# A change to a kernel

A Trainium2 kernel in raw Bass. Each change is traced through the code before it is run; then its result is given, and at the end why.

## The inputs

From the reference program:

~~~python
kernel_name = 'mk_flamingo_gated_d1_seqx_r4_84b567'
~~~

The reference program's inputs, by name, type and shape:

~~~text
x: float32 [32, 256, 256]
ctx_1024: float32 [32, 77, 256]
mask_BxS2_ik0: int32 [32, 77]
g_xattn: float32 [1]
g_ffn: float32 [1]
L0_xattn_Wq: float32 [256, 256]
L0_xattn_bq: float32 [256]
L0_xattn_Wk: float32 [256, 256]
L0_xattn_bk: float32 [256]
L0_xattn_Wv: float32 [256, 256]
L0_xattn_bv: float32 [256]
L0_xattn_Wfc: float32 [256, 256]
L0_xattn_bfc: float32 [256]
L0_ffn_gate_kernel: float32 [256, 8]
L0_ffn_w0_kernel: float32 [8, 256, 512]
L0_ffn_w1_kernel: float32 [8, 256, 512]
L0_ffn_wo_kernel: float32 [8, 512, 256]
~~~

## The kernel

This version passes the check below. Parts that the changes do not touch are left out, as marked.

~~~python
from contextlib import ExitStack
import concourse.bass as bass
from concourse import mybir
F32 = mybir.dt.float32
BF16 = mybir.dt.bfloat16
F32R = mybir.dt.float32r
I32 = mybir.dt.int32
U32 = mybir.dt.uint32
ALU = mybir.AluOpType
ACT = mybir.ActivationFunctionType
AX_X = mybir.AxisListType.X
P = 128
EPS = 1e-5
MASKED = -1e10
TOP_K = 2
ROW = 2
def flamingo_gated_layer(nc, x, ctx_in, mask, g_xattn, g_ffn, Wq, bq, Wk, bk, Wv, bv, Wfc, bfc,
                         gate_kernel, w0, w1, wo, out):
    B, S, D = x.shape
    K2 = ctx_in.shape[1]
    HD = 16
    H = D // HD
    QT = S // P
    NT = B * QT
    DC = D // P
    E, _, F = w0.shape
    FC = F // P
    scale = float(HD) ** -0.5
# ... lines 29 to 36 left out
    HK = H * K2
    CH = -(-HK // P)
# ... lines 39 to 41 left out
    REGION = NT + 1
    MOE_T = NT * TOP_K + E
    SPARE = MOE_T - NT * TOP_K + 1
    RW = D + ROW
    routed = nc.dram_tensor("routed_rows", [(E * REGION + SPARE) * P, RW], F32, kind="Internal").ap()
# ... lines 47 to 54 left out
    split_w = nc.dram_tensor("split_weights", [NQ, P, 2 * QW], F32, kind="Internal").ap()
    with ExitStack() as ctx, ExitStack() as attention:
        memory = ctx
        def sb(name, shape, dt=F32):
            return memory.enter_context(nc.sbuf_tensor(name, shape, dt))
        def ps(name, shape, dt=F32):
            return ctx.enter_context(nc.psum_tensor(name, shape, dt))
        def sem(name):
            return ctx.enter_context(nc.semaphore(name))
# ... lines 64 to 71 left out
        etT = sb("etT", [P, 2, 2, DC, P], F32R)
        hgT = sb("hgT", [P, 2, FC, P], F32R)
        memory = attention
# ... lines 75 to 82 stand in the diff
        gates = sb("gates", [P, 2])
        tanhg = sb("tanhg", [P, 2])
        upper = sb("upper", [P, P], BF16)
# ... lines 86 to 93 left out
        head_i = sb("head_i", [P, CH, H], I32)
        head_f = sb("head_f", [P, CH, H])
        head_lt = sb("head_lt", [P, CH, H])
        head_of = sb("head_of", [P, CH, 3])
        token_id = sb("token_id", [P, NT])
        token_i = sb("token_i", [P, NT], I32)
# ... lines 100 to 105 stand in the diff
        xb = sb("xb", [P, 2, QT, D])
# ... lines 107 to 113 stand in the diff
        qT = sb("qT", [P, 2, 2, DC, S], F32R)
        kT = sb("kT", [P, DC, K2])
# ... lines 116 to 119 left out
        vbd = sb("vbd", [P, 2, CH, 3, VW])
        prob = sb("prob", [P, 2, CH * P])
        probT = sb("probT", [P, CH, P])
# ... lines 123 to 129 stand in the diff
        ve1 = sb("ve1", [P, QT])
        rs1 = sb("rs1", [P, QT])
        neg1 = sb("neg1", [P, QT])
        shift1 = sb("shift1", [P, QT])
        st2 = sb("st2", [P, 6])
# ... lines 135 to 140 stand in the diff
        top = sb("top", [P, 8])
        topi = sb("topi", [P, 8], U32)
# ... lines 143 to 146 left out
        egap = sb("egap", [P, 1])
        wsum = sb("wsum", [P, 1])
        wrec = sb("wrec", [P, 1])
# ... lines 150 to 154 left out
        base_i = sb("base_i", [P, E], I32)
# ... lines 156 to 173 left out
        banks4 = ps("banks4", [P, 4, 512])
        psS, psK, psY = banks4[:, 0:3], banks4[:, 3], banks4[:, 3, D:2 * D]
        psT = ps("psT", [P, 512])
        psG = ps("psG", [P, 512])
        psA = ps("psA", [P, 512])
        psB = ps("psB", [P, 512])
        raw_in, const_in, mask_in, gates_in = sem("raw_in"), sem("const_in"), sem("mask_in"), sem("gates_in")
        raw_w, w_lo, w_hi, split_out, w_in = sem("raw_w"), sem("w_lo"), sem("w_hi"), sem("split_out"), sem("w_in")
        gate_in, moe_in, x_in, ctx_in_s = sem("gate_in"), sem("moe_in"), [sem("x_in0"), sem("x_in1")], [sem("ctx_in0"), sem("ctx_in1")]
        x1_out, pad_out, scattered = [sem("x1_out0"), sem("x1_out1")], sem("pad_out"), [sem(f"scattered{j}") for j in range(4)]
        iota_done, ident_done, dv_const, sel_done = sem("iota_done"), sem("ident_done"), sem("dv_const"), sem("sel_done")
        wT_ps, wT_sb, tanh_done, valid_done = sem("wT_ps"), sem("wT_sb"), sem("tanh_done"), sem("valid_done")
        stat1, mvar1, eps1, rstd1, xn_done = sem("stat1"), sem("mvar1"), sem("eps1"), sem("rstd1"), sem("xn_done")
# ... lines 187 to 194 stand in the diff
        oT_ps, oT_sb, y_ps, x1_done = sem("oT_ps"), sem("oT_sb"), sem("y_ps"), sem("x1_done")
        stat2, mvar2, eps2, rstd2, xn2_done = sem("stat2"), sem("mvar2"), sem("eps2"), sem("rstd2"), sem("xn2_done")
        n2T_ps, n2T_sb, g_ps, r_ps = sem("n2T_ps"), sem("n2T_sb"), sem("g_ps"), sem("r_ps")
        l_cp, l_max, l_idx, l_idf, l_oh, l_any, gap_done = (
            sem(n) for n in ("l_cp", "l_max", "l_idx", "l_idf", "l_oh", "l_any", "gap_done"))
        egap_done, w_sum, w_rec, w_one, w_done = (sem(n) for n in ("egap_done", "w_sum", "w_rec", "w_one", "w_done"))
        pos_done, base_done, pick_done, slotf_done, slot_done = (
            sem(n) for n in ("pos_done", "base_done", "pick_done", "slotf_done", "slot_done"))
        row_copy, row_id = sem("row_copy"), sem("row_id")
        passed = {e.engine: sem(f"passed{n}") for n, e in enumerate((nc.sync, nc.gpsimd, nc.vector))}
        tab, tab_done = sem("tab"), sem("tab_done")
        et_in, etT_ps, etT_hi, etT_lo, h0_ps, h1_ps = [sem("et_in0"), sem("et_in1")], sem("etT_ps"), sem("etT_hi"), sem("etT_lo"), sem("h0_ps"), sem("h1_ps")
        hs_done, hg_done, hgT_ps, hgT_hi, hgT_lo, ey_ps, ey_done, eid_done, added = (
            sem(n) for n in ("hs_done", "hg_done", "hgT_ps", "hgT_hi", "hgT_lo", "ey_ps", "ey_done", "eid_done", "added"))
        CONST_LOADS = 1 + 3 * 2
        N_IOTA, N_SEL = 8, 3
        UNR = 2
        LOOPS = B // UNR
        PEELED = 2
        def batches(eng, body):
# ... lines 215 to 219 left out
            for u in range(UNR):
                body(B - UNR + u, u, LOOPS - 1)
        def tiles(eng, body, n=MOE_T, unroll=4):
            for u in range(unroll):
                body(u, u, 0)
            with eng.Fori(1, n // unroll - 1) as it:
# ... lines 226 to 229 left out
        def known(v, least):
            return not isinstance(v, int) or v >= least
        def below(v, end):
            return not isinstance(v, int) or v < end
        def after(eng, *waits):
            for done, v in waits:
                eng.wait_ge(done, v)
            if waits:
                eng.sem_inc(passed[eng.engine], 1)
        block = ctx.enter_context(nc.Block())
        @block.sync
        def _(sp):
            def load_batch(b, u):
                sp.dma_start(xb[:, u], x_t[b] if isinstance(b, int) else x_t[bass.ds(b, 1)].rearrange("o p t d -> p (o t) d")).then_inc(x_in[u], 16)
                sp.dma_start(cb[:, u], ctx_in[b] if isinstance(b, int) else ctx_in[bass.ds(b, 1)].rearrange("o k d -> k (o d)")).then_inc(ctx_in_s[u], 16)
            sp.dma_start(xb[:, 0], x_t[0]).then_inc(x_in[0], 16)
            sp.dma_start(cb[:, 0], ctx_in[0]).then_inc(ctx_in_s[0], 16)
            for n, w in enumerate((Wk, Wq, Wv, Wfc)):
                sp.dma_start(raw[:, n], w.rearrange("(c p) d -> p c d", p=P)).then_inc(raw_in, 16)
            load_batch(1, 1)
            sp.dma_start(mask_sb, mask.rearrange("b k -> (b k)").rearrange("(o n) -> o n", o=1).to_broadcast([P, B * K2])).then_inc(mask_in, 16)
            sp.dma_start(gate_sb[:], gate_kernel.rearrange("(c p) e -> p c e", p=P)).then_inc(gate_in, 16)
            sp.wait_ge(dv_const, 1)
            sp.dma_start(out[NT * P:NT * P + P, :], pad_rows[:, 0:D]).then_inc(pad_out, 16)
            def load_piece(q):
                for n, w in enumerate((w0, w1)):
                    rows_ = w.rearrange("e k f -> (e k) f")
                    sp.dma_start(w_raw[:, n], rows_[bass.ds(q * P, P), :]).then_inc(raw_w, 16)
                rows_ = wo.rearrange("e k d -> (e k) d")
                src = rows_[bass.ds(q * 2 * P, 2 * P), :].rearrange("(o p) d -> p o d", o=2)
                sp.dma_start(w_raw[:, 2].rearrange("p (o d) -> p o d", o=2), src).then_inc(raw_w, 16)
            def store_piece(q):
                sp.wait_ge(w_lo, FR * (q + 1))
                dst = split_w[q] if isinstance(q, int) else split_w[bass.ds(q, 1)].rearrange("o p n -> p (o n)")
                sp.dma_start(dst, w_part[:].rearrange("p s r f -> p (s r f)").bitcast(F32)).then_inc(split_out, 16)
            def fetch_piece(q):
                if q:
                    sp.wait_ge(w_in, 16 * q)
                sp.dma_start(w_all[:, q].rearrange("p s r f -> p (s r f)").bitcast(F32), split_w[q]).then_inc(w_in, 16)
            load_piece(0)
            def store_x1(i, slot_):
                sp.wait_ge(x1_done, i + 1)
                dst = out[i * P:(i + 1) * P, :] if isinstance(i, int) else out[bass.ds(i * P, P), :]
                sp.dma_start(dst, x1[:, slot_]).then_inc(x1_out[slot_], 16)
            def batch(b, u, n):
                if below(b, B - 2):
                    after(sp, (xn_done, QT * (b + 1)))
                    after(sp, (xg_done, QT * (b + 1)))
                    after(sp, (ctxT_ps, b + 1))
# ... lines 279 to 282 left out
                if not below(b, B - UNR):
                    sp.wait_ge(split_out, 16 * (LOOPS - 1))
                    for q in range(u * DC, (u + 1) * DC):
                        fetch_piece(q)
                if u == 1:
                    store_piece(n)
                    if below(b, B - 1):
                        load_piece(n + 1)
            batches(sp, batch)
            store_x1(NT - 1, 1)
            sp.wait_ge(tab_done, 1)
            for done in scattered:
                sp.wait_ge(done, 32 * NT // 4)
            for e in range(E):
                r = sp.value_load(base_i[0:1, e:e + 1], min_val=e * REGION * P, max_val=e * REGION * P + NT * P)
                sp.dma_start(routed[bass.ds(r, P), :], pad_rows[:]).then_inc(pad_out, 16)
            for s in range(SPARE):
                t0 = (E * REGION + s) * P
                sp.dma_start(routed[t0:t0 + P, :], pad_rows[:]).then_inc(pad_out, 16)
            sp.wait_ge(pad_out, 16 * (1 + E + SPARE))
            for done in x1_out:
                sp.wait_ge(done, 16 * B)
            sp.wait_ge(split_out, 16 * NQ)
            for q in range(EARLY, NQ):
                fetch_piece(q)
        @block.gpsimd
        def _(gp):
# ... lines 310 to 312 left out
            with nc.allow_non_contiguous_dma(reason="biases, one word a partition"):
                for n, v in enumerate((bq, bk, bv)):
                    for a in range(DC):
                        gp.dma_start(bias[:, n, a:a + 1], v[a * P:(a + 1) * P].rearrange("(q o) -> q o", o=1)).then_inc(const_in, 16)
            gp.iota(head_i[:], [[P, CH], [-K2, H]], base=0, channel_multiplier=1).then_inc(iota_done, 1)
# ... lines 318 to 329 left out
            def rstd_1(b):
                after(gp, (mvar1, QT * (b + 1)))
                gp.tensor_scalar(ve1[:], mv1[:, :, 1], EPS, 1.0, ALU.add, ALU.mult).then_inc(eps1, 1)
                gp.tensor_scalar(neg1[:], mv1[:, :, 0], 0.0, -1.0, ALU.add, ALU.mult).then_inc(eps1, 1)
# ... lines 334 to 336 left out
                gp.tensor_tensor(rs1[:], ve1[:], half_neg[:], ALU.pow).then_inc(neg1_done, 1)
                gp.wait_ge(neg1_done, b + 1)
                gp.tensor_tensor(shift1[:], neg1[:], rs1[:], ALU.mult).then_inc(rstd1, 1)
            def spread_keys(b, u):
                after(gp, *([(s_ps, QT * (b - 1))] if known(b, 2) else []))
                gp.tensor_copy(mrow[:, u], masked[:, bass.ds(b * K2, K2)]).then_inc(mrow_done, 1)
                gp.wait_ge(k_sb, b + 1)
                for a, c in ((a, c) for a in range(2) for c in range(DC)):
                    gp.tensor_tensor(kbd[:, u, a, c], kT2[:, a, c].bitcast(F32).rearrange("p (o k) -> p o k", o=1).to_broadcast([P, HC, K2]),
                                     own[:].rearrange("p (h o) -> p h o", o=1).to_broadcast([P, HC, K2]), ALU.mult).then_inc(kbd_done, 1)
            def residual(b, u, n):
# ... lines 348 to 350 left out
                for t in range(QT):
                    gp.tensor_tensor(xg[:, u, t], xb[:, u, t], bfc_rows[:], ALU.add).then_inc(xg_done, 1)
            gp.wait_ge(dv_const, 2)
            rstd_1(0)
            rstd_1(1)
            spread_keys(0, 0)
            residual(0, 0, 0)
# ... lines 358 to 368 stand in the diff
                    gp.indirect_dma_start(out=routed, out_offset=bass.IndirectOffsetOnAxis(ap=slot[:, u4, k:k + 1], axis=0),
                                          in_=rows[:, u4, k, :], in_offset=None).then_inc(scattered[u4], 16)
            def split_low(q, r):
                after(gp, (w_hi, FR * q + r + 1))
                gp.tensor_tensor(w_part[:, 1, r], w_raw[:, r], w_part[:, 0, r].bitcast(F32), ALU.subtract).then_inc(w_lo, 1)
            def batch(b, u, n):
                more, more2 = below(b, B - 1), below(b, B - 2)
                for t in range(QT):
                    i = b * QT + t
                    u4 = u * QT + t
                    if t == 0 and more:
                        spread_keys(b + 1, 1 - u)
                    if known(i, 4):
                        scatter(i - 4, u4)
                    if t == 1 and more:
                        residual(b + 1, 1 - u, n + u)
                    if t == 0 and more2:
# ... lines 386 to 391 stand in the diff
                        split_low(n, u4)
            batches(gp, batch)
# ... lines 394 to 400 stand in the diff
                    after(gp, (etT_ps, t - 1), (eid_done, 2 * (t - 1)))
                r = gp.value_load(tblk_i[0:1, bass.ds(t, 1)], min_val=0, max_val=E * REGION + SPARE - 1)
                gp.dma_start(et[:, u % 2], routed[bass.ds(r * P, P), :]).then_inc(et_in[u % 2], 16)
            def add_rows(t, u):
                after(gp, (ey_done, t + 1), (eid_done, 2 * (t + 1)), *([(added, 16 * t)] if known(t, 1) else []))
                gp.indirect_dma_start(out=out, out_offset=bass.IndirectOffsetOnAxis(ap=eid[:, u:u + 1], axis=0),
                                      in_=ey[:, u % 2, :], in_offset=None, compute_op=ALU.add).then_inc(added, 16)
            gp.wait_ge(tab_done, 1)
            for done in x1_out:
                gp.wait_ge(done, 16 * B)
            gp.wait_ge(pad_out, 16 * (1 + E + SPARE))
            load_rows(0, 0)
            load_rows(1, 1)
            def tile(t, u, q):
                if known(t, 2):
                    add_rows(t - 2, (u - 2) % 4)
# ... lines 417 to 421 left out
            gp.wait_ge(added, 16 * MOE_T)
        @block.scalar
# ... lines 424 to 432 stand in the diff
                if known(b, 1):
                    act.wait_ge(v_nat, b)
                act.copy(ctxT[:].rearrange("p c k -> p (c k)"), psK[:, 0:DC * K2]).then_inc(ctxT_sb, 1)
            def norm_1(b, u):
                act.wait_ge(rstd1, b + 1)
                if known(b, 1):
                    act.wait_ge(xT_ps, b)
                for t in range(QT):
# ... lines 441 to 447 stand in the diff
                    act.activation(qT[:, u, 0, a], psA[:, a * S:(a + 1) * S], ACT.Identity, bias=bias[:, 0, a:a + 1]).then_inc(q_sb, 1)
            def t_evac(i, g):
# ... lines 450 to 452 left out
                    act.wait_ge(o_ps, i)
                act.copy(probT[:, c0:c1].rearrange("p c q -> p (c q)"), psT[:, 0:(c1 - c0) * P]).then_inc(t_sb, 1)
# ... lines 455 to 470 stand in the diff
                    act.wait_ge(split_out, 16 * q)
                act.copy(w_part[:, 0, r], w_raw[:, r]).then_inc(w_hi, 1)
            def copy_row(i, u4):
                act.wait_ge(xn2_done, i + 1)
                act.copy(rows[:, u4, 1, 0:D], rows[:, u4, 0, 0:D]).then_inc(row_copy, 1)
            def v_first(b):
                act.wait_ge(v_nat, b + 1)
                act.copy(vparts[:, 0], psA[0:K2, 0:D]).then_inc(v_part, 1)
# ... lines 479 to 487 left out
            def batch(b, u, n):
                more, more2 = below(b, B - 1), below(b, B - 2)
                for t in range(QT):
                    i = b * QT + t
                    u4 = u * QT + t
                    t_evac(i, 0)
# ... lines 494 to 499 stand in the diff
                        q_evac(b + 1, 1 - u)
                    t_evac(i, 2)
                    if t == 0 or more:
                        exp_scores(i + 1, 1 - t)
                    if t == 1 and more2:
                        norm_1(b + 2, u)
# ... lines 506 to 511 stand in the diff
                        x_evac(b + 2)
                    if t == 0 and more:
                        v_first(b + 1)
                    if t == 0 and more2:
                        ctx_evac(b + 2)
# ... lines 517 to 527 stand in the diff
                act.copy(etT[:, u % 2, 0].rearrange("p c q -> p (c q)"), psG[:, 0:D]).then_inc(etT_hi, 1)
            def silu(t, u):
                act.wait_ge(h0_ps, t + 1)
                if known(t, 1):
                    act.wait_ge(hgT_ps, t)
                act.activation(hs[:], banks4[:, u % 2], ACT.Silu).then_inc(hs_done, 1)
            def g_evac(t):
# ... lines 535 to 537 left out
                act.copy(hgT[:, 0].rearrange("p c q -> p (c q)"), psT[:]).then_inc(hgT_hi, 1)
            def y_evac(t, u):
# ... lines 540 to 542 left out
                act.activation(ey[:, u % 2], psB[:, 0:D], ACT.Copy, scale=ewt[:, u:u + 1]).then_inc(ey_done, 1)
# ... lines 544 to 554 left out
            y_evac(MOE_T - 1, 3)
        @block.vector
# ... lines 557 to 562 stand in the diff
            dve.memset(one_e[:], 1.0).then_inc(valid_done, 1)
            dve.wait_ge(iota_done, N_IOTA)
            dve.tensor_copy(pad_rows[:, D:D + 1], pad_i[:]).then_inc(valid_done, 1)
            dve.tensor_copy(token_id[:], token_i[:]).then_inc(valid_done, 1)
            dve.tensor_copy(expert_f[:], expert_i[:]).then_inc(valid_done, 1)
# ... lines 568 to 585 stand in the diff
            dve.tensor_scalar(valid[:], mask_sb, 0, None, ALU.not_equal).then_inc(valid_done, 1)
            dve.tensor_scalar(masked[:], mask_sb, 0, MASKED / scale, ALU.is_equal, ALU.mult).then_inc(valid_done, 1)
# ... lines 588 to 598 stand in the diff
                if known(b, 1):
                    dve.wait_ge(rstd1, b)
                for t in range(QT):
                    dve.bn_stats(st1[:, t], xb[:, u, t]).then_inc(stat1, 1)
# ... lines 603 to 621 stand in the diff
                    dve.wait_ge(kbd_done, 2 * DC * b)
                for a in range(DC):
                    dve.scalar_tensor_tensor(out=kT[:, a], in0=psK[:, a * K2:(a + 1) * K2], scalar=bias[:, 1, a:a + 1],
                                             in1=valid[:, bass.ds(b * K2, K2)], op0=ALU.add, op1=ALU.mult).then_inc(k_raw, 1)
                dve.wait_ge(k_raw, DC * (b + 1))
                dve.tensor_copy(kT2[:, 0], kT[:]).then_inc(k_hi, 1)
                dve.wait_ge(k_hi, b + 1)
                dve.tensor_tensor(kT2[:, 1], kT[:], kT2[:, 0].bitcast(F32), ALU.subtract).then_inc(k_sb, 1)
                dve.wait_ge(k_sb, b + 1)
            def v_split(b):
                dve.wait_ge(v_part, 3 * b + 1)
                dve.tensor_tensor(vrest[:], psA[0:K2, 0:D], vparts[:, 0], ALU.subtract).then_inc(v_rest, 1)
# ... lines 634 to 636 left out
                dve.tensor_tensor(vparts[:, 2], vrest[:], vparts[:, 1], ALU.subtract).then_inc(v_part, 1)
            def v_evac(b, u):
                dve.wait_ge(v_ps, b + 1)
                dve.tensor_tensor(vbd[:, u, :, :, 0:HD].rearrange("p c h d -> p (c h) d"),
                                  psA[:, 0:CH * 3 * HD].rearrange("p (n d) -> p n d", d=HD),
                                  head_of[:].rearrange("p c (h o) -> p (c h) o", o=1).to_broadcast([P, CH * 3, HD]), ALU.mult).then_inc(v_sb, 1)
            def softmax_shift(i, t):
# ... lines 644 to 650 left out
                for sv, h0, n, k in parts:
                    dve.tensor_tensor(prob[:, t, h0 * K2:(h0 + n * k) * K2].rearrange("p (n h k) -> p n h k", n=n, k=K2), sv,
                                      mx[:, t, h0:h0 + n * k].rearrange("p (n h o) -> p n h o", n=n, o=1).to_broadcast([P, n, k, K2]),
                                      ALU.subtract).then_inc(s_sub, 1)
            def o_norm(i):
                dve.wait_ge(o_ps, i + 1)
                ov = psB[:, 0:H * VW].rearrange("p (h d) -> p h d", d=VW)
                dve.reciprocal(rden[:], ov[:, :, HD]).then_inc(o_rec, 1)
                dve.wait_ge(o_rec, i + 1)
                dve.tensor_tensor(on[:].rearrange("p (h d) -> p h d", d=HD), ov[:, :, 0:HD],
                                  rden[:].rearrange("p (h o) -> p h o", o=1).to_broadcast([P, H, HD]), ALU.mult).then_inc(o_sb, 1)
            def residual_1(i, u, t, b):
                dve.wait_ge(y_ps, i + 1)
# ... lines 664 to 683 stand in the diff
                dve.max_index(topi[:], top[:], logit[:]).then_inc(l_idx, 1)
                if known(i, 1):
                    dve.wait_ge(egap_done, i)
                dve.tensor_tensor(gap[:], top[:, 1:2], top[:, 0:1], ALU.subtract).then_inc(gap_done, 1)
                dve.wait_ge(l_idx, i + 1)
# ... lines 689 to 692 left out
                dve.tensor_tensor(chosen_any[:], chosen[:, 0], chosen[:, 1], ALU.add).then_inc(l_any, 1)
            def free_rows(i):
                dve.wait_ge(r_ps, i + 1)
                dve.tensor_tensor(pos[:], psG[:, D + E:D + 2 * E], base[:], ALU.add).then_inc(pos_done, 1)
# ... lines 697 to 737 stand in the diff
                        k_evac(b + 1)
                    if t == 0 or more:
# ... lines 740 to 747 stand in the diff
                        stats_1(b + 2, u, n + 1)
                    o_norm(i)
# ... lines 750 to 752 left out
                        residual_1(i - 1, u if t else 1 - u, 1 - t, b if t else b - 1)
                    if known(i, 3):
# ... lines 755 to 772 stand in the diff
            steps = [0]
            def step(m):
                m.then_inc(tab, 1)
                steps[0] += 1
                dve.wait_ge(tab, steps[0])
            step(dve.tensor_copy(base_i[:], base[:]))
            step(dve.tensor_tensor(cnt_f[:], base[:], region0[:], ALU.subtract))
            step(dve.tensor_scalar(cnt_f[:], cnt_f[:], float(P - 1), None, ALU.add))
# ... lines 781 to 783 left out
            step(dve.tensor_tensor_scan(tend[:], one_e[:], nt_f[:], 0.0, ALU.mult, ALU.add))
            step(dve.tensor_scalar(skip[:], nt_f[:], -1.0, float(REGION), ALU.mult, ALU.add))
            step(dve.tensor_tensor(past[:], tile_f[:].rearrange("p (t o) -> p t o", o=1).to_broadcast([P, MOE_T, E]),
                                   tend[:].rearrange("p (o e) -> p o e", o=1).to_broadcast([P, MOE_T, E]), ALU.is_ge))
            step(dve.tensor_reduce(texp[:], past[:], AX_X, ALU.add))
# ... lines 789 to 794 left out
            dve.engine_nop().then_inc(tab_done, 1)
            def glu(t, u):
                dve.wait_ge(h1_ps, t + 1)
                dve.wait_ge(hs_done, t + 1)
                dve.tensor_tensor(hs[:], banks4[:, 2 + u % 2], hs[:], ALU.mult).then_inc(hg_done, 1)
            def g_low(t):
                dve.wait_ge(hgT_hi, t + 1)
                dve.tensor_tensor(hgT[:, 1].rearrange("p c q -> p (c q)"), psT[:], hgT[:, 0].rearrange("p c q -> p (c q)").bitcast(F32),
                                  ALU.subtract).then_inc(hgT_lo, 1)
            def e_low(t, u):
                dve.wait_ge(etT_hi, t + 1)
                dve.tensor_tensor(etT[:, u % 2, 1].rearrange("p c q -> p (c q)"), psG[:, 0:D],
                                  etT[:, u % 2, 0].rearrange("p c q -> p (c q)").bitcast(F32), ALU.subtract).then_inc(etT_lo, 1)
# ... lines 808 to 821 left out
        def _(pe):
            pe.wait_ge(ident_done, 2)
            pe.wait_ge(raw_in, 16 * 4)
            for n in range(4):
                for c in range(DC):
                    for o in range(DC):
# ... lines 828 to 834 stand in the diff
                    pe.wait_ge(k_raw, DC * b)
                for c in range(DC):
                    m = pe.transpose(psK[:, c * K2:(c + 1) * K2], cb[:, u, c * P:(c + 1) * P], ident[0:K2, 0:K2])
                m.then_inc(ctxT_ps, 1)
            def keys(b):
                pe.wait_ge(ctxT_sb, b + 1)
                for a in range(2):
                    for c in range(DC):
                        m = pe.matmul(psK[:, a * K2:(a + 1) * K2], wT["wk"][:, c, a * P:(a + 1) * P], ctxT[:, c], start=(c == 0), stop=(c == DC - 1))
                m.then_inc(k_ps, 1)
            def x_T(b):
# ... lines 846 to 848 left out
                for c in range(DC):
                    for t in range(QT):
                        m = pe.transpose(psA[:, c * S + t * P:c * S + (t + 1) * P], xn[:, t, c * P:(c + 1) * P], ident[:])
# ... lines 852 to 861 stand in the diff
                for c in range(DC):
                    m = pe.matmul(psA[0:K2, 0:D], ctxT[:, c], wT["wv"][:, c], start=(c == 0), stop=(c == DC - 1))
                m.then_inc(v_nat, 1)
            def flatten_values(b):
                pe.wait_ge(v_part, 3 * (b + 1))
                for j in range(CH):
                    s = P * j % K2
                    h = first_head[j]
                    for n in range(3):
                        m = pe.matmul(psA[:, j * 3 * HD:(j + 1) * 3 * HD], pick_key[:, s:s + P], vparts[:, n, h * HD:(h + 3) * HD], start=(n == 0), stop=(n == 2))
                m.then_inc(v_ps, 1)
            def scores(i, u, t, b):
                pe.wait_ge(q_lo, DC * (b + 1))
# ... lines 875 to 896 left out
            def attend(i, u, b, g):
# ... lines 898 to 902 left out
                for c in range(*T_GROUPS[g]):
                    h = first_head[c]
                    m = pe.matmul(psB[:, h * VW:(h + 3) * VW], probT[:, c], vbd[:, u, c].rearrange("p h d -> p (h d)"),
                                  start=(c == 0), stop=(c == CH - 1), skip_group_check=True)
                if g == 2:
                    m.then_inc(o_ps, 1)
            def o_T(i):
# ... lines 910 to 912 left out
                for c in range(DC):
                    m = pe.transpose(psY[:, c * P:(c + 1) * P], on[:, c * P:(c + 1) * P], ident[:])
# ... lines 915 to 923 stand in the diff
                if known(i, 1):
                    pe.wait_ge(base_done, i)
                for c in range(DC):
                    m = pe.transpose(psG[:, c * P:(c + 1) * P], rows[:, u4, 0, c * P:(c + 1) * P], ident[:])
                m.then_inc(n2T_ps, 1)
            def gate(i):
                pe.wait_ge(n2T_sb, i + 1)
                for c in range(DC):
                    m = pe.matmul(psG[:, D:D + E], xn2T[:, c], gate_sb[:, c], start=(c == 0), stop=(c == DC - 1))
                m.then_inc(g_ps, 1)
            def rank(i):
                pe.wait_ge(l_any, i + 1)
# ... lines 936 to 942 stand in the diff
            x_T(0)
            keys(0)
# ... lines 945 to 952 left out
            def batch(b, u, n):
                more, more2 = below(b, B - 1), below(b, B - 2)
                for t in range(QT):
                    i = b * QT + t
                    u4 = u * QT + t
# ... lines 958 to 960 left out
                    if t == 0:
                        if more:
                            pe.wait_ge(k_raw, DC * (b + 2))
# ... lines 964 to 1071 left out
def kernel(**inputs):
# ... lines 1073 to 1082 left out
    B, S, D = inputs["x"].shape
# ... lines 1084 to 1087 left out
~~~

## The check

Each version is built for the chip and then run in the instruction-level simulator with its race detector on. The run must end, and the outputs must be finite and agree with the reference within bounds. A version can fail by a data race, a semaphore race, a deadlock, NaN or inf, wrong values, a read of memory that it has not written, or a refusal by the build. The simulator fills memory that was never written with NaN and refuses most reads of bytes that still belong to an earlier tile.

## Change 1, to the kernel above

~~~diff
--- before.py
+++ after.py
@@ -75,8 +75,7 @@
         sb("early_weights", [P, EARLY * 2 * QW])
         w_raw = sb("w_raw", [P, FR, F])
         w_part = sb("w_part", [P, 2, FR, F], F32R)
-        wT = {n: sb(f"{n}T", [P, DC, D]) for n in ("wk", "wv")}
-        wT2 = {n: sb(f"{n}T", [P, 2, DC, D], F32R) for n in ("wq", "wfc")}
+        wT = {n: sb(f"{n}T", [P, DC, D]) for n in ("wk", "wq", "wv", "wfc")}
         gate_sb = sb("gate_sb", [P, DC, E])
         bias = sb("bias", [P, 3, DC])
         bfc_rows = sb("bfc_rows", [P, D])
@@ -100,6 +99,7 @@
         expert_i = sb("expert_i", [P, 2, E], I32)
         expert_f = sb("expert_f", [P, 2, E])
         half_neg = sb("half_neg", [P, 2])
+        neg_one = sb("neg_one", [P, 1])
         region0 = sb("region0", [P, E])
         pad_rows = sb("pad_rows", [P, RW])
         pad_i = sb("pad_i", [P, 1], I32)
@@ -107,7 +107,7 @@
         xg = sb("xg", [P, 2, QT, D])
         cb = sb("cb", [K2, 2, D])
         xn = sb("xn", [P, QT, D])
-        xnT = sb("xnT", [P, 2, DC, S], F32R)
+        xnT = sb("xnT", [P, DC, S])
         ctxT = sb("ctxT", [P, DC, K2])
         vparts = sb("vparts", [K2, 3, D], BF16)
         vrest = sb("vrest", [K2, D])
@@ -123,7 +123,7 @@
         mx = sb("mx", [P, 2, H])
         rden = sb("rden", [P, H])
         on = sb("on", [P, D])
-        onT = sb("onT", [P, 2, DC, P], F32R)
+        onT = sb("onT", [P, DC, P])
         x1 = sb("x1", [P, 2, D])
         st1 = sb("st1", [P, QT, 6])
         mv1 = sb("mv1", [P, QT, 2])
@@ -135,6 +135,8 @@
         mv2 = sb("mv2", [P, 2])
         ve2 = sb("ve2", [P, 1])
         rs2 = sb("rs2", [P, 1])
+        neg2 = sb("neg2", [P, 1])
+        shift2 = sb("shift2", [P, 1])
         rows = sb("rows", [P, 4, TOP_K, RW])
         xn2T = sb("xn2T", [P, DC, P])
         logit = sb("logit", [P, E])
@@ -187,8 +189,8 @@
         xg_done, kbd_done, mrow_done = sem("xg_done"), sem("kbd_done"), sem("mrow_done")
         ctxT_ps, ctxT_sb, xT_ps, xT_sb = sem("ctxT_ps"), sem("ctxT_sb"), sem("xT_ps"), sem("xT_sb")
         k_ps, k_sb, q_ps, q_sb, v_ps, v_sb = (sem(n) for n in ("k_ps", "k_sb", "q_ps", "q_sb", "v_ps", "v_sb"))
-        wT_lo, xT_lo, q_lo, k_raw, k_hi, oT_lo = (sem(n) for n in ("wT_lo", "xT_lo", "q_lo", "k_raw", "k_hi", "oT_lo"))
-        neg1_done = sem("neg1_done")
+        q_lo, k_raw, k_hi = sem("q_lo"), sem("k_raw"), sem("k_hi")
+        neg1_done, neg2_done = sem("neg1_done"), sem("neg2_done")
         v_nat, v_part, v_rest = sem("v_nat"), sem("v_part"), sem("v_rest")
         s_ps, s_max, s_sub, p_done = sem("s_ps"), sem("s_max"), sem("s_sub"), sem("p_done")
         t_ps, t_sb, o_ps, o_rec, o_sb = sem("t_ps"), sem("t_sb"), sem("o_ps"), sem("o_rec"), sem("o_sb")
@@ -358,11 +360,25 @@
             def rstd_2(i):
                 after(gp, (mvar2, i + 1))
                 gp.tensor_scalar(ve2[:], mv2[:, 1:2], EPS, 1.0, ALU.add, ALU.mult).then_inc(eps2, 1)
-                gp.wait_ge(eps2, i + 1)
-                gp.tensor_tensor(rs2[:], ve2[:], half_neg[:, 0:1], ALU.pow).then_inc(rstd2, 1)
+                gp.tensor_scalar(neg2[:], mv2[:, 0:1], 0.0, -1.0, ALU.add, ALU.mult).then_inc(eps2, 1)
+                if known(i, 1):
+                    gp.wait_ge(xn2_done, i)
+                gp.wait_ge(eps2, 2 * (i + 1))
+                gp.tensor_tensor(rs2[:], ve2[:], half_neg[:, 0:1], ALU.pow).then_inc(neg2_done, 1)
+                gp.wait_ge(neg2_done, i + 1)
+                gp.tensor_tensor(shift2[:], neg2[:], rs2[:], ALU.mult).then_inc(rstd2, 1)
             def number_rows(i, u4):
                 after(gp, (xn2_done, i + 1))
                 gp.tensor_copy(rows[:, u4, :, D], token_id[:, bass.ds(i, 1)].to_broadcast([P, TOP_K])).then_inc(row_id, 1)
+            def weigh(i, u4):
+                after(gp, (egap_done, i + 1))
+                gp.tensor_scalar(wsum[:], egap[:], 1.0, 1.0, ALU.add, ALU.mult).then_inc(w_sum, 1)
+                gp.wait_ge(w_sum, i + 1)
+                gp.tensor_tensor(wrec[:], wsum[:], neg_one[:], ALU.pow).then_inc(w_rec, 1)
+                gp.wait_ge(w_rec, i + 1)
+                gp.tensor_tensor(rows[:, u4, 0, D + 1:D + 2], wrec[:], tanhg[:, 1:2], ALU.mult).then_inc(w_one, 1)
+                gp.wait_ge(w_one, i + 1)
+                gp.tensor_tensor(rows[:, u4, 1, D + 1:D + 2], rows[:, u4, 0, D + 1:D + 2], egap[:], ALU.mult).then_inc(w_done, 1)
             def scatter(i, u4):
                 after(gp, (slot_done, i + 1), (w_done, i + 1), (row_copy, i + 1), (row_id, i + 1))
                 for k in range(TOP_K):
@@ -386,6 +402,8 @@
                         rstd_1(b + 2)
                     if known(i, 2):
                         number_rows(i - 2, (u4 - 2) % 4)
+                    if known(i, 3):
+                        weigh(i - 3, (u4 - 3) % 4)
                     if known(i, 1):
                         rstd_2(i - 1)
                     if u4 < FR:
@@ -394,7 +412,9 @@
             number_rows(NT - 2, 2)
             rstd_2(NT - 1)
             number_rows(NT - 1, 3)
-            for i in range(NT - 4, NT):
+            scatter(NT - 4, 0)
+            for i in range(NT - 3, NT):
+                weigh(i, i % 4)
                 scatter(i, i % 4)
             def load_rows(t, u):
                 if known(t, 2):
@@ -424,9 +444,9 @@
         def _(act):
             act.wait_ge(gates_in, 32)
             act.activation(tanhg[:], gates[:], ACT.Tanh).then_inc(tanh_done, 1)
-            for n, dst in enumerate((wT["wk"][:], wT2["wq"][:, 0], wT["wv"][:], wT2["wfc"][:, 0])):
+            for n, name in enumerate(wT):
                 act.wait_ge(wT_ps, n + 1)
-                act.copy(dst.rearrange("p c d -> p (c d)"), banks4[:, n]).then_inc(wT_sb, 1)
+                act.copy(wT[name][:].rearrange("p c d -> p (c d)"), banks4[:, n]).then_inc(wT_sb, 1)
             act.wait_ge(const_in, 16 * CONST_LOADS)
             def ctx_evac(b):
                 act.wait_ge(ctxT_ps, b + 1)
@@ -441,7 +461,7 @@
                     act.activation(xn[:, t], xb[:, u, t], ACT.Identity, bias=shift1[:, t:t + 1], scale=rs1[:, t:t + 1]).then_inc(xn_done, 1)
             def x_evac(b):
                 act.wait_ge(xT_ps, b + 1)
-                act.copy(xnT[:, 0].rearrange("p c s -> p (c s)"), psA[:]).then_inc(xT_sb, 1)
+                act.copy(xnT[:].rearrange("p c s -> p (c s)"), psA[:]).then_inc(xT_sb, 1)
             def q_evac(b, u):
                 act.wait_ge(q_ps, b + 1)
                 for a in range(DC):
@@ -455,16 +475,28 @@
             def exp_scores(i, t):
                 act.wait_ge(s_sub, 2 * (i + 1))
                 act.activation(prob[:, t, 0:HK], prob[:, t, 0:HK], ACT.Exp, scale=scale).then_inc(p_done, 1)
+            def norm_2(i, t, u4, n):
+                act.wait_ge(rstd2, i + 1)
+                if known(n, 1):
+                    act.wait_ge(scattered[u4], 32 * n)
+                act.activation(rows[:, u4, 0, 0:D], x1[:, t], ACT.Identity, bias=shift2[:], scale=rs2[:]).then_inc(xn2_done, 1)
             def n2_evac(i):
                 act.wait_ge(n2T_ps, i + 1)
                 act.copy(xn2T[:].rearrange("p c q -> p (c q)"), psG[:, 0:D]).then_inc(n2T_sb, 1)
+            def l_evac(i):
+                act.wait_ge(g_ps, i + 1)
+                if known(i, 1):
+                    act.wait_ge(l_idx, i)
+                act.copy(logit[:], psG[:, D:D + E]).then_inc(l_cp, 1)
             def exp_gap(i):
                 act.wait_ge(gap_done, i + 1)
+                if known(i, 1):
+                    act.wait_ge(w_done, i)
                 act.activation(egap[:], gap[:], ACT.Exp).then_inc(egap_done, 1)
             def o_evac(i):
                 act.wait_ge(oT_ps, i + 1)
                 for c in range(DC):
-                    act.activation(onT[:, 0, c], psY[:, c * P:(c + 1) * P], ACT.Identity, bias=bias[:, 2, c:c + 1]).then_inc(oT_sb, 1)
+                    act.activation(onT[:, c], psY[:, c * P:(c + 1) * P], ACT.Identity, bias=bias[:, 2, c:c + 1]).then_inc(oT_sb, 1)
             def split_high(q, r):
                 act.wait_ge(raw_w, 16 * 3 * (q + 1))
                 if known(q, 1):
@@ -494,6 +526,8 @@
                     if known(i, 1):
                         o_evac(i - 1)
                     t_evac(i, 1)
+                    if known(i, 2):
+                        norm_2(i - 2, t, (u4 - 2) % 4, n if u4 >= 2 else n - 1)
                     if known(i, 3):
                         exp_gap(i - 3)
                     if t == 0 and more:
@@ -506,6 +540,8 @@
                     if known(i, 2):
                         n2_evac(i - 2)
                         copy_row(i - 2, (u4 - 2) % 4)
+                    if known(i, 2):
+                        l_evac(i - 2)
                     if u4 < FR:
                         split_high(n, u4)
                     if t == 1 and more2:
@@ -517,11 +553,15 @@
             batches(act, batch)
             o_evac(NT - 1)
             exp_gap(NT - 3)
+            norm_2(NT - 2, 0, 2, LOOPS - 1)
             n2_evac(NT - 2)
             copy_row(NT - 2, 2)
+            l_evac(NT - 2)
             exp_gap(NT - 2)
+            norm_2(NT - 1, 1, 3, LOOPS - 1)
             n2_evac(NT - 1)
             copy_row(NT - 1, 3)
+            l_evac(NT - 1)
             exp_gap(NT - 1)
             def e_evac(t, u):
                 act.wait_ge(etT_ps, t + 1)
@@ -557,6 +597,7 @@
         def _(dve):
             dve.memset(pad_rows[:, 0:D], 0.0).then_inc(dv_const, 1)
             dve.memset(pad_rows[:, D + 1:D + 2], 0.0).then_inc(valid_done, 1)
+            dve.memset(neg_one[:], -1.0).then_inc(valid_done, 1)
             dve.memset(half_neg[:], -0.5).then_inc(valid_done, 1)
             dve.memset(ones[:], 1.0).then_inc(valid_done, 1)
             dve.memset(share[:], 1.0 / P).then_inc(valid_done, 1)
@@ -568,18 +609,18 @@
             dve.tensor_copy(tile_f[:], tile_i[:]).then_inc(valid_done, 1)
             dve.tensor_copy(head_f[:], head_i[:]).then_inc(valid_done, 1)
             dve.tensor_copy(own_f[:], own_i[:]).then_inc(valid_done, 1)
-            dve.wait_ge(valid_done, 11)
+            dve.wait_ge(valid_done, 12)
             dve.tensor_scalar(head_lt[:], head_f[:], K2 - 0.5, None, ALU.is_lt).then_inc(valid_done, 1)
             dve.tensor_scalar(own_lt[:], own_f[:], HD - 0.5, None, ALU.is_lt).then_inc(valid_done, 1)
             dve.tensor_scalar(region0[:], expert_f[:, 0], float(REGION * P), None, ALU.mult).then_inc(valid_done, 1)
             dve.tensor_scalar(base[:], expert_f[:, 0], float(REGION * P), None, ALU.mult).then_inc(valid_done, 1)
-            dve.wait_ge(valid_done, 15)
+            dve.wait_ge(valid_done, 16)
             dve.scalar_tensor_tensor(out=own[:], in0=own_f[:], scalar=-0.5, in1=own_lt[:], op0=ALU.is_gt, op1=ALU.mult).then_inc(valid_done, 1)
             dve.scalar_tensor_tensor(out=head_f[:], in0=head_f[:], scalar=-0.5, in1=head_lt[:], op0=ALU.is_gt, op1=ALU.mult).then_inc(valid_done, 1)
-            dve.wait_ge(valid_done, 17)
+            dve.wait_ge(valid_done, 18)
             for c in range(CH):
                 dve.tensor_copy(head_of[:, c], head_f[:, c, first_head[c]:first_head[c] + 3]).then_inc(valid_done, 1)
-            dve.wait_ge(valid_done, 17 + CH)
+            dve.wait_ge(valid_done, 18 + CH)
             for u in range(2):
                 dve.tensor_copy(vbd[:, u, :, :, HD], head_of[:]).then_inc(valid_done, 1)
             dve.wait_ge(mask_in, 16)
@@ -588,11 +629,11 @@
             dve.wait_ge(const_in, 16 * CONST_LOADS)
             dve.wait_ge(tanh_done, 1)
             dve.tensor_scalar(bfc_rows[:], bfc_rows[:], tanhg[:, 0:1], None, ALU.mult).then_inc(valid_done, 1)
-            dve.wait_ge(valid_done, 22 + CH)
+            dve.wait_ge(valid_done, 23 + CH)
             dve.memset(prob[:, :, HK:CH * P], 0.0).then_inc(valid_done, 1)
             dve.wait_ge(ident_done, 2)
             dve.tensor_copy(pick_key[:].rearrange("p (o k) -> p o k", o=3), ident[0:K2, 0:K2].rearrange("p (o k) -> p o k", o=1).to_broadcast([K2, 3, K2])).then_inc(valid_done, 1)
-            dve.wait_ge(valid_done, 24 + CH)
+            dve.wait_ge(valid_done, 25 + CH)
             dve.engine_nop().then_inc(dv_const, 1)
             def stats_1(b, u, n):
                 dve.wait_ge(x_in[u], 16 * (n + 1))
@@ -603,19 +644,12 @@
                 after(dve, (stat1, QT * (b + 1)))
                 for t in range(QT):
                     dve.bn_aggr(mv1[:, t], st1[:, t]).then_inc(mvar1, 1)
-            def x_low(b):
-                dve.wait_ge(xT_sb, b + 1)
-                dve.tensor_tensor(xnT[:, 1].rearrange("p c s -> p (c s)"), psA[:], xnT[:, 0].rearrange("p c s -> p (c s)").bitcast(F32), ALU.subtract).then_inc(xT_lo, 1)
             def biased_low(dst, ps_part, bias_part, high):
                 return dve.scalar_tensor_tensor(out=dst, in0=ps_part, scalar=bias_part, in1=high.bitcast(F32), op0=ALU.add, op1=ALU.subtract)
             def q_low(b, u):
                 dve.wait_ge(q_sb, DC * (b + 1))
                 for a in range(DC):
                     biased_low(qT[:, u, 1, a], psA[:, a * S:(a + 1) * S], bias[:, 0, a:a + 1], qT[:, u, 0, a]).then_inc(q_lo, 1)
-            def o_low(i):
-                dve.wait_ge(oT_sb, DC * (i + 1))
-                for c in range(DC):
-                    biased_low(onT[:, 1, c], psY[:, c * P:(c + 1) * P], bias[:, 2, c:c + 1], onT[:, 0, c]).then_inc(oT_lo, 1)
             def k_evac(b):
                 dve.wait_ge(k_ps, b + 1)
                 if known(b, 1):
@@ -664,20 +698,14 @@
                 dve.wait_ge(xg_done, QT * (b + 1))
                 if known(b, 1):
                     dve.wait_ge(x1_out[t], 16 * b)
+                if known(i, 2):
+                    dve.wait_ge(xn2_done, i - 1)
                 dve.scalar_tensor_tensor(out=x1[:, t], in0=psY, scalar=tanhg[:, 0:1], in1=xg[:, u, t], op0=ALU.mult, op1=ALU.add).then_inc(x1_done, 1)
                 dve.wait_ge(x1_done, i + 1)
                 dve.bn_stats(st2[:], x1[:, t]).then_inc(stat2, 1)
-                after(dve, (stat2, i + 1))
+                after(dve, (stat2, i + 1), *([(rstd2, i)] if known(i, 1) else []))
                 dve.bn_aggr(mv2[:], st2[:]).then_inc(mvar2, 1)
-            def norm_2(i, t, u4, n):
-                dve.wait_ge(rstd2, i + 1)
-                dve.wait_ge(mvar2, i + 1)
-                if known(n, 1):
-                    dve.wait_ge(scattered[u4], 32 * n)
-                dve.tensor_scalar(rows[:, u4, 0, 0:D], x1[:, t], mv2[:, 0:1], rs2[:, 0:1], ALU.subtract, ALU.mult).then_inc(xn2_done, 1)
             def choose(i):
-                dve.wait_ge(g_ps, i + 1)
-                dve.tensor_copy(logit[:], psG[:, D:D + E]).then_inc(l_cp, 1)
                 after(dve, (l_cp, i + 1))
                 dve.max(top[:], logit[:]).then_inc(l_max, 1)
                 after(dve, (l_max, i + 1))
@@ -697,41 +725,25 @@
                 dve.wait_ge(pos_done, i + 1)
                 dve.tensor_tensor(base[:], psG[:, D + 2 * E:D + 3 * E], base[:], ALU.add).then_inc(base_done, 1)
             def place(i, u4):
-                dve.wait_ge(egap_done, i + 1)
-                dve.tensor_scalar(wsum[:], egap[:], 1.0, None, ALU.add).then_inc(w_sum, 1)
                 dve.tensor_tensor(picked[:], chosen[:], pos[:].rearrange("p (o e) -> p o e", o=1).to_broadcast([P, TOP_K, E]), ALU.mult).then_inc(pick_done, 1)
-                dve.wait_ge(w_sum, i + 1)
-                dve.reciprocal(wrec[:], wsum[:]).then_inc(w_rec, 1)
                 dve.wait_ge(pick_done, i + 1)
                 dve.tensor_reduce(slotf[:], picked[:], AX_X, ALU.add).then_inc(slotf_done, 1)
-                dve.wait_ge(w_rec, i + 1)
-                dve.tensor_tensor(rows[:, u4, 0, D + 1:D + 2], wrec[:], tanhg[:, 1:2], ALU.mult).then_inc(w_one, 1)
                 dve.wait_ge(slotf_done, i + 1)
                 dve.tensor_copy(slot[:, u4], slotf[:]).then_inc(slot_done, 1)
-                dve.wait_ge(w_one, i + 1)
-                dve.tensor_tensor(rows[:, u4, 1, D + 1:D + 2], rows[:, u4, 0, D + 1:D + 2], egap[:], ALU.mult).then_inc(w_done, 1)
                 dve.wait_ge(base_done, i + 1)
             stats_1(0, 0, 0)
-            for name, n in (("wq", 1), ("wfc", 3)):
-                dve.wait_ge(wT_sb, n + 1)
-                high, low = (wT2[name][:, a].rearrange("p c d -> p (c d)") for a in range(2))
-                dve.tensor_tensor(low, banks4[:, n], high.bitcast(F32), ALU.subtract).then_inc(wT_lo, 1)
             stats_1(1, 1, 0)
-            x_low(0)
             k_evac(0)
             q_low(0, 0)
             v_split(0)
             v_evac(0, 0)
             softmax_shift(0, 0)
             k_evac(1)
-            x_low(1)
             def batch(b, u, n):
                 more, more2 = below(b, B - 1), below(b, B - 2)
                 for t in range(QT):
                     i = b * QT + t
                     u4 = u * QT + t
-                    if known(i, 2):
-                        norm_2(i - 2, t, (u4 - 2) % 4, n if u4 >= 2 else n - 1)
                     if known(i, 3):
                         free_rows(i - 3)
                     if t == 0 and known(b, 1) and more:
@@ -740,8 +752,6 @@
                         softmax_shift(i + 1, 1 - t)
                     if t == 1 and more:
                         v_split(b + 1)
-                    if known(i, 1):
-                        o_low(i - 1)
                     if t == 0 and more:
                         q_low(b + 1, 1 - u)
                     if t == 0 and more2:
@@ -755,18 +765,13 @@
                         place(i - 3, (u4 - 3) % 4)
                     if known(i, 2):
                         choose(i - 2)
-                    if t == 1 and more2:
-                        x_low(b + 2)
             batches(dve, batch)
-            o_low(NT - 1)
             free_rows(NT - 3)
             place(NT - 3, 1)
-            norm_2(NT - 2, 0, 2, LOOPS - 1)
             residual_1(NT - 1, 1, 1, B - 1)
             choose(NT - 2)
             free_rows(NT - 2)
             place(NT - 2, 2)
-            norm_2(NT - 1, 1, 3, LOOPS - 1)
             choose(NT - 1)
             free_rows(NT - 1)
             place(NT - 1, 3)
@@ -828,7 +833,6 @@
                         m = pe.transpose(banks4[:, n, (c * DC + o) * P:(c * DC + o + 1) * P], raw[:, n, o, c * P:(c + 1) * P], ident[:])
                 m.then_inc(wT_ps, 1)
             PARTS = ((0, 0), (0, 1), (1, 0))
-            STEPS = [(a, w, c) for a, w in PARTS for c in range(DC)]
             def ctx_T(b, u, n):
                 pe.wait_ge(ctx_in_s[u], 16 * (n + 1))
                 if known(b, 1):
@@ -852,10 +856,9 @@
                 m.then_inc(xT_ps, 1)
             def queries(b):
                 pe.wait_ge(xT_sb, b + 1)
-                pe.wait_ge(xT_lo, b + 1)
                 for a in range(DC):
-                    for j, (x_part, w_part_, c) in enumerate(STEPS):
-                        m = pe.matmul(psA[:, a * S:(a + 1) * S], wT2["wq"][:, w_part_, c, a * P:(a + 1) * P], xnT[:, x_part, c], start=(j == 0), stop=(j == len(STEPS) - 1))
+                    for c in range(DC):
+                        m = pe.matmul(psA[:, a * S:(a + 1) * S], wT["wq"][:, c, a * P:(a + 1) * P], xnT[:, c], start=(c == 0), stop=(c == DC - 1))
                 m.then_inc(q_ps, 1)
             def values(b):
                 pe.wait_ge(q_lo, DC * (b + 1))
@@ -915,9 +918,8 @@
                 m.then_inc(oT_ps, 1)
             def project(i):
                 pe.wait_ge(oT_sb, DC * (i + 1))
-                pe.wait_ge(oT_lo, DC * (i + 1))
-                for j, (o_part, w_part_, c) in enumerate(STEPS):
-                    m = pe.matmul(psY, onT[:, o_part, c], wT2["wfc"][:, w_part_, c], start=(j == 0), stop=(j == len(STEPS) - 1))
+                for c in range(DC):
+                    m = pe.matmul(psY, onT[:, c], wT["wfc"][:, c], start=(c == 0), stop=(c == DC - 1))
                 m.then_inc(y_ps, 1)
             def n2_T(i, u4):
                 pe.wait_ge(xn2_done, i + 1)
@@ -936,7 +938,6 @@
                 pe.matmul(psG[:, D + E:D + 2 * E], upper[:], chosen_any[:], start=True, stop=True)
                 pe.matmul(psG[:, D + 2 * E:D + 3 * E], ones[:], chosen_any[:], start=True, stop=True).then_inc(r_ps, 1)
             pe.wait_ge(wT_sb, 4)
-            pe.wait_ge(wT_lo, 2)
             pe.wait_ge(dv_const, 2)
             pe.wait_ge(gate_in, 16)
             ctx_T(0, 0, 0)
~~~

### Trace

1. The diff by hunk.
   - `wT2` goes; `wT` holds four F32 weights. `xnT` and `onT` lose their high/low axis and become F32.
   - New tiles `neg_one`, `neg2` and `shift2`. Semaphores `wT_lo, xT_lo, oT_lo` go; `neg2_done` comes.
   - Pool: `rstd_2` also makes `neg2` and `shift2`. New `weigh` writes `wsum`, `wrec`, the `rows` weight columns and `w_done`, in the batch loop and in a rewritten tail.
   - ACT: `x_evac` and `o_evac` target the new shapes; `norm_2` and `l_evac` arrive; `exp_gap` gains a wait on `w_done`; the tail is reordered.
   - DVE: a `neg_one` memset and shifted `valid_done` counts; `x_low`, `o_low`, `norm_2`, the logit copy and the weight arithmetic leave; `residual_1` gains waits.
   - PE: `queries` and `project` use single F32 products, with the low-part waits gone.

2. Weights. `for n, name in enumerate(wT)` follows the dict order wk, wq, wv, wfc, and the load order is `(Wk, Wq, Wv, Wfc)`. Each `banks4[:, n]` therefore lands under the right name. PE waits for `wT_sb` 4 before use. F32 operands already occur in `values` (`ctxT`, `wT["wv"]`). Space shrinks: each of wq and wfc loses its second copy, and the three new tiles are one word or so per partition.

3. `valid_done` counts. One memset is added before the first wait, so 11 becomes 12. The later thresholds 16, 18, 18 + CH, 23 + CH and 25 + CH each rise by one. Pool reads `neg_one` and `tanhg` after `gp.wait_ge(dv_const, 2)`, and DVE posts that after waiting for `valid_done` and `tanh_done`. Both are written before `weigh` reads them.

4. `rstd_2` on Pool. `eps2` rises by 2 per tile and the wait is `2 * (i + 1)`, so tile 0 needs 2 and tile 1 needs 4. Could `neg2` be overwritten while the previous `shift2` product still reads it? Pool first waits for `mvar2` i + 1, and DVE's `bn_aggr` for tile i follows `(rstd2, i)`, so the previous product is complete. `rs2` and `shift2` are rewritten only after `gp.wait_ge(xn2_done, i)`, when ACT has read them. `mv2` is held by that same `rstd2` wait.

5. `x1`. ACT now reads `x1[:, t]`. DVE's next write to that slot, for tile i, waits for `xn2_done` i - 1, which means `norm_2(i - 2)` is complete; the slot alternates by two, so the count fits.

6. Waits that left DVE with the removed blocks.
   - `scattered[u4]` used to guard DVE's `slot` write. Now `place(i)` follows `choose(i)`, which waits for `l_cp` i + 1; ACT issues that copy after `norm_2(i)`, which waits for `scattered[u4]`. The order carries through.
   - `weigh` writes `rows` after `egap_done` i + 1, posted by ACT after the same wait.
   - `o_low` waited for `oT_sb`, which kept `on` from being rewritten under `o_T(i - 1)`. ACT runs `o_evac(i - 1)` before `t_evac(i, 2)`, and `o_norm(i)` waits for `o_ps`. The waits inside `attend` are left out, so that link is only partly visible.

7. `l_evac`. It writes `logit` after `l_idx` i, so DVE's `max_index` of the previous tile is finished. PE's next write into `psG` is `rank`, after `l_any`, which depends on `l_cp`. The Trainium skill's PSUM page says two engines on one bank and quadrant collide; here the semaphores separate the reader from PE.

8. The steady loop: can `weigh` and `exp_gap` hold each other? In iteration i, ACT runs `norm_2(i - 2)` and then `exp_gap(i - 3)`, which waits for `w_done` i - 3. Pool supplied that in iteration i - 1 with `weigh(i - 4)`. Pool's `weigh(i - 3)` in iteration i waits for `egap_done` i - 2, which that `exp_gap(i - 3)` posts. For i = 3, `exp_gap(0)` needs nothing and `weigh(0)` follows. For i = 4, `exp_gap(1)` needs `w_done` 1, given in iteration 3. No cycle among these lines. Where PE places `n2_T` and `gate` relative to the attention transposes is left out, so no claim is made there.

9. The tails, with counts. The last loop trip, i = NT - 1, runs `weigh(NT - 4)`. Thereafter `w_done` is NT - 3; `weigh` alone now increments it.
   - Pool's tail order: `number_rows(NT - 2, 2)`, `rstd_2(NT - 1)`, `number_rows(NT - 1, 3)`, `scatter(NT - 4, 0)`, and only then `weigh(NT - 3)` as the loop's first trip.
   - ACT's tail order: `exp_gap(NT - 3)`, `norm_2(NT - 2, ...)`, `n2_evac`, `copy_row`, `l_evac(NT - 2)`, `exp_gap(NT - 2)`, `norm_2(NT - 1, ...)`.

10. Following the tail. `exp_gap(NT - 3)` needs `w_done` NT - 3, which is present. `norm_2(NT - 2)` needs `rstd2` NT - 1, given by Pool's last loop trip, and posts `xn2_done` NT - 1. Pool passes `number_rows(NT - 2)` and can run `rstd_2(NT - 1)` once DVE supplies `mvar2` NT. Pool then reaches `number_rows(NT - 1)`, whose `after(gp, (xn2_done, i + 1))` asks for `xn2_done` NT.
    Only `norm_2(NT - 1)` on ACT posts that. Ahead of it on ACT stands `exp_gap(NT - 2)`, whose `act.wait_ge(w_done, i)` asks for NT - 2 while the count is NT - 3. The missing increment comes from `weigh(NT - 3)`, which stands behind `number_rows(NT - 1)` on Pool.

11. Is there another way out of the cycle? DVE's old `w_done` increment in `place` is deleted, and `weigh(NT - 3)` is not called in the loop, since `i - 3` stops at NT - 4. Each engine runs its own instruction stream in order, as the skill's architecture page has it with one program counter per engine, so neither wait can be stepped over. ACT waits for Pool and Pool waits for ACT, whatever the timing.

12. Weighing. Buffer orders, counts and shapes traced above hold on the printed lines, apart from the unseen PE order. The tail cycle between `exp_gap(NT - 2)` and `number_rows(NT - 1)` is certain on every schedule that reaches the tail, and no earlier fault was found. The forecast is that the kernel hangs after the last batch, before the routed rows are complete.

Verdict before the run: it deadlocks (chance of passing: 3 in 100).

### Result

The version deadlocked.

~~~text
DeadlockException: Deadlock detected!
simulate(): machine quiescent with 6 timeline(s) still parked — deadlock:
  Core 0: ACT waits for PL, PL waits for ACT.
  The program has branches, so an instruction said to be still to come may never run.
  Core 0: ACT is stuck at I-2247 (Activation, kernel.py:495): w_done (Sem189) is 61 and must be >= 62. PL I-1194 (TensorTensor, kernel.py:381) would add 1, but comes 12 instructions after I-1173, where PL is stuck; 2 more instructions would add to it.
  Core 0: PL is stuck at I-1173 (EventSemaphore, just before kernel.py:372): xn2_done (Sem173) is 63 and must be >= 64. ACT I-2250 (Activation, kernel.py:482) would add 1, but comes 2 instructions after I-2247, where ACT is stuck.
  Core 0: SP is stuck at I-267 (EventSemaphore, just before kernel.py:299): tab_done (Sem201) is 0 and must be >= 1. DVE I-3533 (ISA, kernel.py:800) would add 1, but comes 29 instructions after I-3478, where DVE is stuck.
  Core 0: PE is stuck at I-5291 (EventSemaphore, just before kernel.py:929): xn2_done (Sem173) is 63 and must be >= 64. ACT I-2250 (Activation, kernel.py:482) would add 1, but comes 2 instructions after I-2247, where ACT is stuck.
  Core 0: DVE is stuck at I-3478 (EventSemaphore, just before kernel.py:710): l_cp (Sem178) is 63 and must be >= 64. ACT I-2257 (TensorCopy, kernel.py:490) would add 1, but comes 6 instructions after I-2247, where ACT is stuck.
~~~

## Trying a fix

Step 10 found this cycle. ACT's `w_done` 61 against 62 is `exp_gap(NT - 2)`; PL's `xn2_done` 63 against 64 is `number_rows(NT - 1, 3)`, with NT = 64. The repair tried here runs `weigh(NT - 3)` before that wait; moving the call keeps the guard on `egap`.

~~~diff
--- before.py
+++ after.py
@@ -412,7 +412,9 @@
             number_rows(NT - 2, 2)
             rstd_2(NT - 1)
+            weigh(NT - 3, 1)
             number_rows(NT - 1, 3)
             scatter(NT - 4, 0)
-            for i in range(NT - 3, NT):
+            scatter(NT - 3, 1)
+            for i in range(NT - 2, NT):
                 weigh(i, i % 4)
                 scatter(i, i % 4)
~~~

`weigh(NT - 3, 1)` needs only `egap_done` 62, from the earlier `exp_gap(NT - 3)`. It raises `w_done` to 62, so ACT reaches `norm_2(NT - 1)` and frees Pool, PE and DVE. `weigh(NT - 2)` then supplies 63 for the last `exp_gap`. Each tile is still weighed and scattered once, in order. The remaining risk is a fault in the expert phase or a wrong value, which the hang hid; both seem unlikely. Chance of passing: 90 in 100.

The patched version passed the check.

The pass confirms that the moved call breaks the tail cycle and that the expert phase ends with values within bounds; the patched version was not run on a chip. The patch cures the fault and keeps the whole change. The `egap_done` wait of `weigh(NT - 3, 1)` now stands ahead of `scatter(NT - 4, 0)`, but it adds no new dependency on ACT: that scatter already stood behind `number_rows(NT - 1, 3)`, which needs `norm_2(NT - 1)`, and ACT issues that after `exp_gap(NT - 3)`.

## Why change 1 failed

The deciding rule comes from the code: a wait cannot be met when its increment stands behind another engine's wait on work that the first engine issues only after its own wait. Before the change DVE's `place` incremented `w_done`, `exp_gap` did not wait on it and `norm_2` ran on DVE, so ACT and Pool could not close this loop. A chip would hang too (not run); the Trainium skill's page on debugging hangs names unsatisfiable semaphore waits as a usual cause.

The trace in hindsight. The forecast was right. Step 10 decided it, with steps 9 and 11 closing the counts. One clause of step 1 is false: the ACT tail is not reordered, it only gains four calls (`norm_2` and `l_evac`, twice each). Nothing later rests on it.

The first run reached the tail, so the steady loop of step 8 does not deadlock before it. Step 6's `on` link through `attend` and step 8's PE order rested on left-out lines. The patched version passed with the race detector on, so neither brought a fault in that run, and no second fault showed behind the deadlock.

To carry over. When work with its semaphore increment moves to another engine and a wait on it is added elsewhere, unroll the hand-written tails of both engines with final counts, since a loop that is free of cycles does not show that its tail order is.
